# A change to a kernel

A Trainium2 kernel in raw Bass. Each change is traced through the code before it is run; then its result is given, and at the end why.

## The inputs

From the reference program:

~~~python
kernel_name = 'mk_hybrid_d1_jaxref_r4_32e7fc'
~~~

The reference program's inputs, by name, type and shape:

~~~text
L0_attn_a_x: float32 [4, 512, 512]
L0_attn_a_w_in: float32 [6144, 512]
L0_attn_a_w_out: float32 [512, 2048]
L0_attn_b_Wqa: float32 [512, 384]
L0_attn_b_Wqb: float32 [384, 2048]
L0_attn_b_Wkva: float32 [512, 192]
L0_attn_b_Wkvb: float32 [128, 3072]
L0_attn_b_Wo: float32 [2048, 512]
L0_ffn_gate_w: float32 [512, 8]
L0_ffn_w1: float32 [8, 512, 256]
L0_ffn_b1: float32 [8, 256]
L0_ffn_w2: float32 [8, 256, 512]
L0_ffn_b2: float32 [8, 512]
L0_ffn_shared_w1: float32 [512, 512]
L0_ffn_shared_b1: float32 [512]
L0_ffn_shared_w2: float32 [512, 512]
L0_ffn_shared_b2: float32 [512]
~~~

## The kernel

This version passes the check below. Parts that the changes do not touch are left out, as marked.

~~~python
from contextlib import ExitStack
import numpy as np
import concourse.bass as bass
from concourse import mybir
F32 = mybir.dt.float32
F32R = mybir.dt.float32r
ALU = mybir.AluOpType
ACT = mybir.ActivationFunctionType
AX = mybir.AxisListType
P = 128
D = 512
KD = D // P
B = 4
S = 512
NT = S // P
H = 16
DH = 128
HALF = 64
QUARTER = 32
KQ = 3
E = 8
NE = E + 2
HF = 256
KH = HF // P
SCALE = float(DH) ** -0.5
EPS = 1e-5
BIG = 1.0e30
FLT_MAX = 3.0e38
HI, LO = 0, 1
PT_AT = [0, 512, 1152, 1024]
PT_MOV = [(0, 0, 512), (512, 128, 384), (1152, 256, 256), (896, 256, 256)]
PT_ZERO = 896
PT_COLS = 1408
S_AT = [0, 128, 384, 768]
S_COLS = 1280
def product(nc, out, hi, lo, mov_hi, mov_lo, first, last):
    nc.tensor.matmul(out, hi, mov_hi, start=first, stop=False)
    nc.tensor.matmul(out, hi, mov_lo, start=False, stop=False)
    return nc.tensor.matmul(out, lo, mov_hi, start=False, stop=last)
def constants(nc, pool, m):
    nc.gpsimd.memset(m.ident[:, :], 0.0).then_inc(m.const_set, 1)
# ... lines 42 to 54 left out
CONSTS = 4 + E + 2 + 2
def norm_bank(m, r, t):
    return m.bank[(6 if r == 0 else 3) + t % 2]
def norm_stats_vector(nc, dve, m, n, r, b):
    c = B * r + b
    for t in range(NT):
        nc.vector.bn_stats(m.stats[:, b, t, :], m.x[:, b * NT + t, :]).then_inc(n.stats_done, 1)
    for t in range(NT):
        dve.wait_ge(n.stats_done, c * NT + t + 1)
        nc.vector.bn_aggr(m.moments[:, b, t, :], m.stats[:, b, t, :]).then_inc(n.moments_done, 1)
    dve.wait_ge(n.moments_done, NT * (c + 1))
    nc.vector.tensor_scalar_add(m.var[:, b, :], m.moments[:, b, :, 1], EPS).then_inc(n.var_done, 1)
    square, product_, factor = (m.newt[:, b, i, :] for i in range(3))
    dve.wait_ge(n.root_done, c + 1)
    nc.vector.reciprocal(m.rstd0[:, b, :], m.root[:, b, :]).then_inc(n.newton, 1)
    dve.wait_ge(n.newton, 5 * c + 1)
    nc.vector.tensor_tensor(square, m.rstd0[:, b, :], m.rstd0[:, b, :], ALU.mult).then_inc(n.newton, 1)
    dve.wait_ge(n.newton, 5 * c + 2)
    nc.vector.tensor_tensor(product_, square, m.var[:, b, :], ALU.mult).then_inc(n.newton, 1)
    dve.wait_ge(n.newton, 5 * c + 3)
    nc.vector.tensor_scalar(factor, product_, -0.5, 1.5, ALU.mult, ALU.add).then_inc(n.newton, 1)
    dve.wait_ge(n.newton, 5 * c + 4)
    nc.vector.tensor_tensor(m.rstd[:, b, :], m.rstd0[:, b, :], factor, ALU.mult).then_inc(n.newton, 1)
    dve.wait_ge(n.newton, 5 * c + 5)
def normalise(nc, dve, m, n, r, b, t):
    done = NT * (B * r + b) + t
    if done >= 2:
        dve.wait_ge(n.turned, done - 1)
    nc.vector.tensor_scalar(m.xn[:, t % 2, :], m.x[:, b * NT + t, :], m.moments[:, b, t, 0:1],
                            m.rstd[:, b, t:t + 1], ALU.subtract, ALU.mult).then_inc(n.normed, 1)
def norm_start_vector(nc, dve, m, n, r, b):
    normalise(nc, dve, m, n, r, b, 0)
    normalise(nc, dve, m, n, r, b, 1)
def norm_tile_vector(nc, dve, m, n, r, b, t):
    dve.wait_ge(n.xt_hi, NT * (B * r + b) + t + 1)
    at = (slice(None), b, slice(None), slice(t * P, t * P + P))
    nc.vector.tensor_tensor(m.xT[LO][at], norm_bank(m, r, t)[:, :].rearrange("p (k n) -> p k n", k=KD),
                            m.xT[HI][at].bitcast(F32), ALU.subtract).then_inc(n.xt_lo, 1)
    if t + 2 < NT:
        normalise(nc, dve, m, n, r, b, t + 2)
def norm_root_scalar(nc, act, m, n, r, b):
    act.wait_ge(n.var_done, B * r + b + 1)
    nc.scalar.activation(m.root[:, b, :], m.var[:, b, :], ACT.Sqrt).then_inc(n.root_done, 1)
def norm_tile_scalar(nc, act, m, n, r, b, t):
    act.wait_ge(n.turned, NT * (B * r + b) + t + 1)
    nc.scalar.activation(m.xT[HI][:, b, :, t * P:t * P + P],
                         norm_bank(m, r, t)[:, :].rearrange("p (k n) -> p k n", k=KD),
                         ACT.Copy).then_inc(n.xt_hi, 1)
def norm_tile_tensor(nc, pe, m, n, r, b, t):
    done = NT * (B * r + b) + t
    pe.wait_ge(n.normed, done + 1)
    if done >= 2:
        pe.wait_ge(n.xt_lo, done - 1)
    for k in range(KD):
        last = nc.tensor.transpose(norm_bank(m, r, t)[:, k * P:k * P + P],
                                   m.xn[:, t % 2, k * P:k * P + P], m.ident[:, :])
    last.then_inc(n.turned, 1)
OPEN = -1
def nothing(*_):
    pass
def scores_of(m, t):
    n = max(256, (t + 1) * P)
    return m.bank[max(t - 1, 0)][:, (256 if t == 1 else 0):(256 if t == 1 else 0) + n], n
def attend_tensor(nc, pe, m, a, mla, input_ready, first=nothing, after=nothing):
    parts = 3
    def keys(b):
        return (m.xT[HI][:, b, KQ, :], m.xT[LO][:, b, KQ, :]) if mla else (m.k[HI][:, :], m.k[LO][:, :])
    def scores(u, b):
        pe.wait_ge(a.q_lo, u + 1)
        pe.wait_ge(a.k_lo, u + 1)
        k_hi, k_lo = keys(b)
        for t in range(NT):
            out, n = scores_of(m, t)
            at = slice(t * P, t * P + P)
            product(nc, out, m.q[HI][:, at], m.q[LO][:, at], k_hi[:, 0:n], k_lo[:, 0:n],
                    True, True).then_inc(a.scores_done, 1)
    def turn(u):
        pe.wait_ge(a.probs_ready, NT * (u + 1))
        for group in ((0,), (1,), (3, 2)):
            col = 0
            for j in group:
                for t in range(j, NT):
                    last = nc.tensor.transpose(m.bank[min(j, 2)][:, col:col + P],
                                               m.s[:, S_AT[t] + j * P:S_AT[t] + j * P + P], m.ident[:, :])
                    col += P
            last.then_inc(a.pt_done, 1)
    def times_v(u):
        pe.wait_ge(a.v_lo, u + 1)
        for j in range(NT):
            if j < 3:
                pe.wait_ge(a.pt_lo, 3 * u + j + 1)
            src, q0, n = PT_MOV[j]
            at = slice(j * DH, j * DH + DH)
            last = product(nc, m.bank[5][:, q0:q0 + n], m.v[HI][:, at], m.v[LO][:, at],
                           m.pt_hi[:, src:src + n], m.pt_lo[:, src:src + n], j == 0, j == NT - 1)
        last.then_inc(a.av_done, 1)
    def output(v, slot, tiles):
        if tiles[0] == 0:
            pe.wait_ge(a.o_lo, v + 1)
        for t in tiles:
            ge(pe, a.y_added, NT * v + t - 1)
            at = slice(t * P, t * P + P)
            product(nc, m.bank[6 + t % 2][:, :], m.o[HI][:, at], m.o[LO][:, at],
                    m.wo[HI][:, slot, :], m.wo[LO][:, slot, :], True, True).then_inc(a.y_done, 1)
    def project_q(s, h, b):
# ... lines 160 to 166 left out
        else:
            ge(pe, a.vt_copied, s)
        kn = KQ if mla else KD
        for k in range(kn):
            at = slice(k * DH, k * DH + DH)
# ... lines 172 to 187 left out
    def project_v(s, h, b):
        if b == 0:
            pe.wait_ge(a.w_lo, parts * h + 3)
        pe.wait_ge(a.q_lo, s + 1)
        for k in range(KD):
            at = slice(1024 + k * DH, 1024 + k * DH + DH)
            last = product(nc, m.bank[3][:, :], m.w[HI][:, at], m.w[LO][:, at],
                           m.xT[HI][:, b, k, :], m.xT[LO][:, b, k, :], k == 0, k == KD - 1)
        last.then_inc(a.proj_done, 1)
    def combine(s, h):
        pe.wait_ge(a.w_lo, parts * h + 3)
        pe.wait_ge(a.nope_out, s + 1)
        pe.wait_ge(a.rope_out, s + 1)
        product(nc, m.bank[3][:, :], m.w[HI][:, 576:576 + DH], m.w[LO][:, 576:576 + DH],
                m.w[HI][:, 1024:1536], m.w[LO][:, 1024:1536], True, True).then_inc(a.combined, 1)
    def turn_v(s):
        pe.wait_ge(a.vt_copied, s + 1)
        pe.wait_ge(a.k_lo, s + 1)
        for t in range(NT):
            last = nc.tensor.transpose(m.bank[4][:, t * DH:t * DH + DH], m.vt[:, t * P:t * P + P], m.ident[:, :])
        last.then_inc(a.v_turned, 1)
    def step(h, b, n1, n2, new=True, hook=nothing):
        s = 4 * h + b
        u, v = s - 1, s - 2
        bu, slot = (b - 1) % B, (h if b >= 2 else h - 1) % 2
        if n1:
            scores(u, bu)
        if isinstance(h, int) and h == 0:
            input_ready(b)
        if new and mla:
            project_q(s, h, b)
        if n2:
            if b == 2:
                pe.wait_ge(a.wo_lo, h + 1)
            output(v, slot, (0, 1))
        if new and not mla:
            project_q(s, h, b)
        hook(b, 0)
        if n1:
            turn(u)
        if new:
            project_k(s, h, b)
            hook(b, 1)
            if not mla:
                project_v(s, h, b)
                hook(b, 2)
            elif b == 0:
                combine(s, h)
        if n2 and mla:
            output(v, slot, (2, 3))
        if n1:
            times_v(u)
        if n2 and not mla:
            output(v, slot, (2, 3))
        if new and not mla:
            turn_v(s)
        hook(b, 3)
# ... lines 245 to 252 left out
    step(H, 0, True, True, new=False)
    after(1)
    step(H, 1, False, True, new=False)
def attend_scalar(nc, act, m, a, mla, free, first=nothing, mid=nothing, after=nothing):
    parts = weight_parts(mla)
    proj = 2 if mla else 3
# ... lines 259 to 286 left out
    def exps(u, b):
        for t in range(NT):
            act.wait_ge(a.masked, NT * u + t + 1)
            at = m.s[:, S_AT[t]:S_AT[t] + (t + 1) * P]
            nc.scalar.activation(at, at, ACT.Exp, bias=m.top[:, b, t:t + 1], scale=-1.0,
                                 accum_out=m.rowsum[:, b, t:t + 1]).then_inc(a.probs_ready, 1)
    def probs_hi(u):
        for g, (dst, n, src) in enumerate(((0, 512, 0), (512, 384, 1), (1024, 384, 2))):
            act.wait_ge(a.pt_done, 3 * u + g + 1)
            nc.scalar.activation(m.pt_hi[:, dst:dst + n], m.bank[src][:, 0:n], ACT.Copy).then_inc(a.pt_hi, 1)
    def step(h, b, n1, new=True, mid=None, hook=nothing):
        s = 4 * h + b
        u, bu = s - 1, (b - 1) % B
# ... lines 300 to 322 left out
        if new:
            act.wait_ge(a.proj_done, proj * s + 2)
            if mla:
                nc.scalar.activation(m.xT[HI][0:HALF, b, KQ, :], m.bank[4][0:HALF, :], ACT.Copy).then_inc(a.k_hi, 1)
                if b == 0:
                    act.wait_ge(a.combined, h + 1)
# ... lines 329 to 365 left out
    step(H, 0, True, new=False, mid=lambda: mid(1))
    after(1)
def attend_vector(nc, dve, m, a, mla, first=nothing, mid=nothing, after=nothing):
    proj = 2 if mla else 3
    def mask_and_max(u, b):
        for t in range(NT):
            out, _ = scores_of(m, t)
            n = (t + 1) * P
            nc.vector.tensor_tensor_reduce(
                out=m.s[:, S_AT[t]:S_AT[t] + n], in0=out[:, 0:n], in1=m.mask[:, S - n:S], scale=-SCALE,
                scalar=FLT_MAX, op0=ALU.add, op1=ALU.min, accum_out=m.top[:, b, t:t + 1]).then_inc(a.masked, 1)
    def add_output(v, b, tiles):
        for t in tiles:
            dve.wait_ge(a.y_done, NT * v + t + 1)
            xt = m.x[:, b * NT + t, :]
            nc.vector.scalar_tensor_tensor(out=xt, in0=m.bank[6 + t % 2][:, :], scalar=m.inv[:, b, t:t + 1],
                                           in1=xt, op0=ALU.mult, op1=ALU.add).then_inc(a.y_added, 1)
    def probs_lo(u):
        for g, (dst, n, src) in enumerate(((0, 512, 0), (512, 384, 1), (1024, 384, 2))):
            dve.wait_ge(a.pt_hi, 3 * u + g + 1)
            nc.vector.tensor_tensor(m.pt_lo[:, dst:dst + n], m.bank[src][:, 0:n],
                                    m.pt_hi[:, dst:dst + n].bitcast(F32), ALU.subtract).then_inc(a.pt_lo, 1)
    def rest(out, bank, hi, done):
        return nc.vector.tensor_tensor(out, bank, hi.bitcast(F32), ALU.subtract).then_inc(done, 1)
    def step(h, b, n1, n2, new=True, mid=None, hook=nothing):
        s = 4 * h + b
        u, v, bu, bv = s - 1, s - 2, (b - 1) % B, (b - 2) % B
        if n1:
            dve.wait_ge(a.scores_done, NT * (u + 1))
        if n2:
            nc.vector.reciprocal(m.inv[:, bv, :], m.rowsum[:, bv, :]).then_inc(a.inverted, 1)
        if n1:
            mask_and_max(u, bu)
        if new and mla:
            dve.wait_ge(a.proj_done, proj * s + 1)
            ge(dve, a.rope_added, s)
            rotate(nc, m, m.bank[3]).then_inc(a.rope_out, 1)
        if n2:
            dve.wait_ge(a.inverted, v + 1)
            add_output(v, bv, (0, 1))
        if mid:
            mid()
        hook(b, OPEN)
        if new and not mla:
            dve.wait_ge(a.q_hi, s + 1)
            rest(m.q[LO][:, :], m.bank[3][:, :], m.q[HI][:, :], a.q_lo)
        hook(b, 0)
        if n1:
            probs_lo(u)
        if new:
            dve.wait_ge(a.k_hi, s + 1)
            if mla:
                rest(m.xT[LO][0:HALF, b, KQ, :], m.bank[4][0:HALF, :], m.xT[HI][0:HALF, b, KQ, :], a.k_lo)
                if b == 0:
                    dve.wait_ge(a.wo_hi, h + 1)
                    flat = m.bank[3][:, :].rearrange("p (a n) -> p a n", a=1)
                    rest(m.wo[LO][:, one(h % 2), :], flat, m.wo[HI][:, one(h % 2), :], a.wo_lo)
            else:
                rest(m.k[LO][:, :], m.bank[4][:, :], m.k[HI][:, :], a.k_lo)
            hook(b, 1)
            hook(b, 2)
        if n2:
            add_output(v, bv, (2, 3))
        if n1:
            dve.wait_ge(a.o_hi, u + 1)
            rest(m.o[LO][:, :], m.bank[5][:, :], m.o[HI][:, :], a.o_lo)
        if new and not mla:
            dve.wait_ge(a.v_hi, s + 1)
            rest(m.v[LO][:, :], m.bank[4][:, :], m.v[HI][:, :], a.v_lo)
        hook(b, 3)
# ... lines 436 to 440 left out
    for b in range(B):
        step(H - 1, b, True, True, mid=(lambda: mid(0)) if b == B - 1 else None)
    after(0)
    step(H, 0, True, True, new=False, mid=lambda: mid(1))
    after(1)
    step(H, 1, False, True, new=False)
def weight_parts(mla):
    if mla:
        return ((0, 384), (0, 384)), ((384, 576), (512, 704)), ((0, 512), (1024, 1536))
    return tuple(((512 * i, 512 * i + 512),) * 2 for i in range(3))
def attend_gpsimd(nc, pool, m, a, mla):
    def rest_w(h, part):
        pool.wait_ge(a.w_hi, 3 * h + part + 1)
        src, dst = weight_parts(mla)[part]
        at = slice(dst[0], dst[1])
        raw = m.wo_raw if mla and part == 2 else m.w_raw
        nc.gpsimd.tensor_tensor(m.w[LO][:, at], raw[:, src[0]:src[1]], m.w[HI][:, at].bitcast(F32),
                                ALU.subtract).then_inc(a.w_lo, 1)
    def rest_wo(h):
        pool.wait_ge(a.wo_hi, h + 1)
        at = one(h % 2)
        nc.gpsimd.tensor_tensor(m.wo[LO][:, at, :], m.wo_raw[:, 0:D].rearrange("p (a n) -> p a n", a=1),
                                m.wo[HI][:, at, :].bitcast(F32), ALU.subtract).then_inc(a.wo_lo, 1)
    def head(h):
        if not mla or isinstance(h, int) and h == 0:
            for part in range(3):
                rest_w(h, part)
        if not mla:
            rest_wo(h)
            return
        for b in range(B):
            s = 4 * h + b
            pool.wait_ge(a.rope_out, s + 1)
            ge(pool, a.q_lo, s)
            ge(pool, a.v_lo, s)
            if b == 0:
                pool.wait_ge(a.w_lo, 3 * (h + 1))
            nc.gpsimd.tensor_tensor(m.qf[HALF:P, :], m.ra[HALF:P, :], m.rb[HALF:P, :],
                                    ALU.add).then_inc(a.rope_added, 1)
            ahead = b == B - 1 and not last_head(h)
            if ahead:
                pool.wait_ge(a.rope_added, s + 1)
                rest_w(h + 1, 0)
            pool.wait_ge(a.q_hi, s + 1)
            nc.gpsimd.tensor_tensor(m.q[LO][:, :], m.qf[:, :], m.q[HI][:, :].bitcast(F32),
                                    ALU.subtract).then_inc(a.q_lo, 1)
            if ahead:
                rest_w(h + 1, 1)
                rest_w(h + 1, 2)
            pool.wait_ge(a.v_hi, s + 1)
            nc.gpsimd.tensor_tensor(m.v[LO][:, :], m.ctok[:, b, :], m.v[HI][:, :].bitcast(F32),
                                    ALU.subtract).then_inc(a.v_lo, 1)
    head(0)
    with pool.Fori(1, H - 1 if mla else H) as h:
        head(h)
    if mla:
        head(H - 1)
def load_head(sp, m, a, w_dram, wo_dram, h):
    sp.dma_start(m.w_raw[:, 0:w_dram.shape[2]], w_dram[one(h), :, :].rearrange("h p n -> p (h n)")).then_inc(a.w_loaded, 16)
    sp.dma_start(m.wo_raw[:, 0:D], wo_dram[one(h), :, :].rearrange("h p n -> p (h n)")).then_inc(a.wo_loaded, 16)
def attend_sync(nc, sp, m, a, mla, w_dram, wo_dram):
    with sp.Fori(1, H) as h:
        sp.wait_ge(a.w_lo, 3 * h)
        if not mla:
            sp.wait_ge(a.wo_lo, h)
        load_head(sp, m, a, w_dram, wo_dram, h)
def last_head(h):
    return isinstance(h, int) and h == H - 1
def one(i):
    return slice(i, i + 1) if isinstance(i, int) else bass.ds(i, 1)
def ge(eng, sem, value):
    if not isinstance(value, int) or value > 0:
        eng.wait_ge(sem, value)
def rotate(nc, m, bank):
    e, o = HALF, HALF + QUARTER
    nc.vector.tensor_tensor(m.ra[e:P, :], bank[e:P, :], m.rope[e:P, 0, :], ALU.mult)
    nc.vector.tensor_tensor(m.rb[e:o, :], bank[o:P, :], m.rope[o:P, 1, :], ALU.mult)
    return nc.vector.tensor_tensor(m.rb[o:P, :], bank[e:o, :], m.rope[e:o, 1, :], ALU.mult)
LATENT_BANK = [0, 1, 2, 5, 6]
def latent_tensor(nc, pe, m, l, input_ready, first):
    for b in range(B):
        input_ready(b)
        for c in range(KQ + 2):
            if b == 0 and c == 0:
                pe.wait_ge(l.w_lo, 1)
            if b == 0 and c == KQ:
                pe.wait_ge(l.w_lo, 2)
            if b:
                if c <= KQ:
                    pe.wait_ge(l.lo, (KQ + 1) * (b - 1) + c + 1)
                else:
                    pe.wait_ge(l.rope_out, b)
            for k in range(KD):
                at = slice(k * 384 + c * P, k * 384 + c * P + P) if c < KQ else \
                    slice(k * 192 + HALF * (c - KQ), k * 192 + HALF * (c - KQ) + P)
                w = m.w if c < KQ else m.wo1
                last = product(nc, m.bank[LATENT_BANK[c]][:, :], w[HI][:, at], w[LO][:, at],
                               m.xT[HI][:, b, k, :], m.xT[LO][:, b, k, :], k == 0, k == KD - 1)
            last.then_inc(l.done, 1)
            if c:
                first(b, c - 1)
        pe.wait_ge(l.ckv_out, b + 1)
        ge(pe, l.tok_out, b)
        for t in range(NT):
            last = nc.tensor.transpose(m.bank[7][:, t * P:t * P + P], m.ckv32[:, t * P:t * P + P], m.ident[:, :])
        last.then_inc(l.tok_done, 1)
    pe.wait_ge(l.lo, (KQ + 1) * B)
    pe.wait_ge(l.rope_lo, B)
def latent_scalar(nc, act, m, l, f, first):
    act.wait_ge(l.w_loaded, 16)
    act.wait_ge(f.up_done, KH * B * NE)
    nc.scalar.activation(m.w[HI][:, :], m.w_raw[:, :], ACT.Copy).then_inc(l.w_hi, 1)
    act.wait_ge(l.wkva_loaded, 16)
    act.wait_ge(f.y_done, NT * B * NE)
    nc.scalar.activation(m.wo1[HI][:, 0:768], m.wo_raw[:, 0:768], ACT.Copy).then_inc(l.w_hi, 1)
    for b in range(B):
        for i in range(OPEN, NT):
            first(b, i)
        act.wait_ge(l.done, (KQ + 2) * b + KQ + 1)
        nc.scalar.activation(m.ckv32[:, :], m.bank[5][:, :], ACT.Copy).then_inc(l.ckv_out, 1)
        act.wait_ge(l.done, (KQ + 2) * (b + 1))
        for c in range(KQ + 1):
            out = m.xT[HI][:, b, c, :] if c < KQ else m.ckv[HI][:, b, :]
            nc.scalar.activation(out, m.bank[LATENT_BANK[c]][:, :], ACT.Copy).then_inc(l.hi, 1)
        act.wait_ge(l.rope_added, b + 1)
        nc.scalar.activation(m.xT[HI][HALF:P, b, KQ, :], m.qf[HALF:P, :], ACT.Copy).then_inc(l.rope_hi, 1)
        act.wait_ge(l.tok_done, b + 1)
        nc.scalar.activation(m.ctok[:, b, :], m.bank[7][:, :], ACT.Copy).then_inc(l.tok_out, 1)
def latent_vector(nc, dve, m, l, first):
    for b in range(B):
        for i in range(OPEN, NT):
            first(b, i)
        dve.wait_ge(l.done, (KQ + 2) * (b + 1))
        ge(dve, l.rope_added, b)
        rotate(nc, m, m.bank[6]).then_inc(l.rope_out, 1)
        for c in range(KQ + 1):
            dve.wait_ge(l.hi, (KQ + 1) * b + c + 1)
            lo, hi = (m.xT[LO][:, b, c, :], m.xT[HI][:, b, c, :]) if c < KQ else (m.ckv[LO][:, b, :], m.ckv[HI][:, b, :])
            nc.vector.tensor_tensor(lo, m.bank[LATENT_BANK[c]][:, :], hi.bitcast(F32), ALU.subtract).then_inc(l.lo, 1)
def latent_gpsimd(nc, pool, m, l):
# ... lines 581 to 583 left out
    for b in range(B):
# ... lines 585 to 590 left out
        pool.wait_ge(l.rope_hi, b + 1)
        nc.gpsimd.tensor_tensor(m.xT[LO][HALF:P, b, KQ, :], m.qf[HALF:P, :],
                                m.xT[HI][HALF:P, b, KQ, :].bitcast(F32), ALU.subtract).then_inc(l.rope_lo, 1)
    pool.wait_ge(l.rope_lo, B)
CHAIN = 23
GAP = 14
GROUP = 32
BIAS_ROWS = 3 * GROUP
def gate_vector(nc, dve, m, g, b):
    count = [CHAIN * b]
    def then(op):
        count[0] += 1
        op.then_inc(g.chain, 1)
        dve.wait_ge(g.chain, count[0])
    def wide(x):
        return x[:, :].rearrange("p (n a) -> p n a", a=1).to_broadcast([P, NT, E])
    def first_of_largest(top, pick):
        then(nc.vector.tensor_reduce(top[:, :], m.logits[:, :, :], axis=AX.X, op=ALU.max))
        then(nc.vector.tensor_tensor(pick[:, :, :], m.logits[:, :, :], wide(top), ALU.is_equal))
        then(nc.vector.tensor_tensor(pick[:, :, :], pick[:, :, :], m.ramp[:, :, :], ALU.mult))
        then(nc.vector.tensor_reduce(m.rank[:, :], pick[:, :, :], axis=AX.X, op=ALU.max))
        then(nc.vector.tensor_tensor(pick[:, :, :], pick[:, :, :], wide(m.rank), ALU.is_equal))
# ... lines 613 to 636 left out
Y_BANK = [2, 5, 6, 7]
def expert_tensor(nc, pe, m, f, g, input_ready, first=nothing, after=nothing):
    def up(s, e, b, hook=nothing):
        if b == 0:
            pe.wait_ge(f.w1_lo, e + 1)
        for j in range(KH):
# ... lines 643 to 648 left out
            hook(j)
    def down(u, half, hook=nothing, biases=None):
        pe.wait_ge(f.h_lo, KH * (u + 1))
        if biases is not None:
# ... lines 653 to 674 left out
    def turn_logits(b):
        pe.wait_ge(g.lt_out, b + 1)
        ge(pe, g.gt_out, b)
        for t in range(NT):
            last = nc.tensor.transpose(m.bank[4][:, t * 2 * E:t * 2 * E + 2 * E], m.lt[:, t * P:t * P + P],
                                       m.ident[0:2 * E, 0:2 * E])
        last.then_inc(g.logits_done, 1)
    def turn_gates(b):
        pe.wait_ge(g.chain, CHAIN * (b + 1))
        for t in range(NT):
            last = nc.tensor.transpose(m.bank[4][0:BIAS_ROWS, t * P:t * P + P], m.packed[:, t, :].bitcast(F32),
                                       m.ident[:, :])
        last.then_inc(g.gt_done, 1)
    def step(e, b, biases=None):
        s = B * e + b
        up(s, e, b)
        if b == 1:
            pe.wait_ge(f.w2_lo, e + 1)
        down(s - 1, (b - 1) % 2, biases=biases)
    for b in range(B):
        input_ready(b)
        up(b, 0, b, hook=lambda j: first(b, j))
        if b:
            if b == 1:
                pe.wait_ge(f.w2_lo, 1)
            down(b - 1, (b - 1) % 2, hook=lambda t: first(b, 2 + t // 2) if t % 2 else None)
        else:
            first(b, 2)
            first(b, 3)
    for b in range(B):
        s = B + b
        logits(b)
        up(s, 1, b, hook=lambda j: None if j else turn_logits(b))
        if b == 1:
            pe.wait_ge(f.w2_lo, 2)
        down(s - 1, (b - 1) % 2, biases=b - 1 if b else None)
        turn_gates(b)
    for b in range(B):
        step(2, b, biases=None if b else B - 1)
    with pe.Fori(3, NE - 1) as e:
        for b in range(B):
            step(e, b)
    for b in range(B):
        step(NE - 1, b)
        if b >= 2:
            after(b - 2)
    down(B * NE - 1, 1)
def split_w1(nc, act, m, f, e):
    act.wait_ge(f.w1_loaded, 16 * e + 16)
    nc.scalar.activation(m.w[HI][:, 0:KD * HF], m.w_raw[:, 0:KD * HF], ACT.Copy).then_inc(f.w1_hi, 1)
    nc.scalar.activation(m.bias[:, :], m.b1[:, one(e), :], ACT.Copy).then_inc(f.bias_set, 1)
def expert_scalar(nc, act, m, f, g, a, first=nothing, mid=nothing, after=nothing):
    def step(e, b, n1, gates=False, hook=nothing):
        s = B * e + b
        hook(b, OPEN)
        if b == 0 and n1:
            act.wait_ge(f.up_done, KH * s)
            split_w1(nc, act, m, f, e)
        if gates:
            act.wait_ge(g.lt_done, b + 1)
            nc.scalar.activation(m.lt[:, :], m.bank[3][0:2 * E, :], ACT.Copy).then_inc(g.lt_out, 1)
        act.wait_ge(f.bias_set, e + 1)
        for j in range(KH):
            act.wait_ge(f.up_done, KH * s + j + 1)
            ge(act, f.h_lo, KH * s - KH + j + 1)
            nc.scalar.activation(m.hid[:, j, :], m.bank[j][:, :], ACT.Gelu,
                                 bias=m.bias[:, j:j + 1]).then_inc(f.gelu_done, 1)
            act.wait_ge(f.gelu_done, KH * s + j + 1)
            if j == 0 and not (isinstance(e, int) and s < 2):
                act.wait_ge(f.y_done, NT * (s - 1))
            nc.scalar.activation(m.h[HI][:, b % 2, j, :], m.hid[:, j, :], ACT.Copy).then_inc(f.h_hi, 1)
            hook(b, j)
        hook(b, 2)
        hook(b, 3)
        if gates:
            act.wait_ge(g.chain, CHAIN * b + GAP)
            nc.scalar.activation(m.gap_exp[:, :], m.gap[:, :], ACT.Exp).then_inc(g.exp_done, 1)
        if b == 0:
            act.wait_ge(f.w2_loaded, 16 * e + 16)
            if n1:
                act.wait_ge(f.y_done, NT * s)
            else:
                act.wait_ge(a.y_done, NT * B * H)
            nc.scalar.activation(m.wo[HI][:, :, :], m.wo_raw[:, :].rearrange("p (k n) -> p k n", k=KH), ACT.Copy).then_inc(f.w2_hi, 1)
        if gates:
            act.wait_ge(g.gt_done, b + 1)
            nc.scalar.activation(m.gt[:, :], m.bank[4][0:BIAS_ROWS, :], ACT.Copy).then_inc(g.gt_out, 1)
    for b in range(B):
        step(0, b, False, hook=first)
    for b in range(B):
        step(1, b, True, gates=True)
    with act.Fori(2, NE - 1) as e:
        for b in range(B):
            step(e, b, True)
    for b in range(B):
        step(NE - 1, b, True)
        if b >= 2:
            mid(b - 2)
            after(b - 2)
def expert_vector(nc, dve, m, f, g, first=nothing, mid=nothing, after=nothing):
    def add(u, b, e, tiles=range(NT)):
        for t in tiles:
            dve.wait_ge(f.y_done, NT * u + t + 1)
            xt = m.x[:, b * NT + t, :]
            nc.vector.scalar_tensor_tensor(out=xt, in0=m.bank[Y_BANK[t]][:, :], scalar=m.gates[:, b * NT + t, one(e)],
                                           in1=xt, op0=ALU.mult, op1=ALU.add).then_inc(f.y_added, 1)
    def step(e, b, n1, gates=False, hook=nothing):
        s = B * e + b
        hook(b, OPEN)
        for j in range(KH):
            dve.wait_ge(f.h_hi, KH * s + j + 1)
            nc.vector.tensor_tensor(m.h[LO][:, b % 2, j, :], m.hid[:, j, :], m.h[HI][:, b % 2, j, :].bitcast(F32),
                                    ALU.subtract).then_inc(f.h_lo, 1)
            hook(b, j)
        if gates:
            gate_vector(nc, dve, m, g, b)
        if n1:
            add(s - 1, (b - 1) % B, e if b else e - 1, (0, 1))
        hook(b, 2)
        if n1:
            add(s - 1, (b - 1) % B, e if b else e - 1, (2, 3))
        hook(b, 3)
    for b in range(B):
        step(0, b, b >= 1, hook=first)
    for b in range(B):
        step(1, b, True, gates=True)
    with dve.Fori(2, NE - 1) as e:
        for b in range(B):
            step(e, b, True)
    for b in range(B):
        step(NE - 1, b, True)
        if b >= 2:
            mid(b - 2)
            after(b - 2)
    add(B * NE - 1, B - 1, NE - 1)
def expert_gpsimd(nc, pool, m, f):
    def expert(e):
        n = KD * HF
        pool.wait_ge(f.w1_hi, e + 1)
        nc.gpsimd.tensor_tensor(m.w[LO][:, 0:n], m.w_raw[:, 0:n], m.w[HI][:, 0:n].bitcast(F32),
                                ALU.subtract).then_inc(f.w1_lo, 1)
        pool.wait_ge(f.w2_hi, e + 1)
        nc.gpsimd.tensor_tensor(m.wo[LO][:, :, :], m.wo_raw[:, :].rearrange("p (k n) -> p k n", k=KH),
                                m.wo[HI][:, :, :].bitcast(F32), ALU.subtract).then_inc(f.w2_lo, 1)
    expert(0)
    with pool.Fori(1, NE) as e:
        expert(e)
def expert_sync(nc, sp, m, f, a, w1, w2):
    def expert(e, first):
        if first:
            sp.wait_ge(a.w_lo, 3 * H)
            sp.wait_ge(a.wo_lo, H)
        else:
            sp.wait_ge(f.w1_lo, e)
        sp.dma_start(m.w_raw[:, 0:KD * HF], w1[one(e), :, :].rearrange("e p n -> p (e n)")).then_inc(f.w1_loaded, 16)
        if not first:
            sp.wait_ge(f.w2_lo, e)
        sp.dma_start(m.wo_raw[:, :], w2[one(e), :, :].rearrange("e p n -> p (e n)")).then_inc(f.w2_loaded, 16)
    expert(0, True)
    with sp.Fori(1, NE) as e:
        expert(e, False)
class NormSems:
    def __init__(self, sem):
# ... lines 838 to 846 left out
class AttendSems:
    def __init__(self, sem, mla):
# ... lines 849 to 871 left out
        self.y_done = sem("y_done")
        self.y_added = sem("y_added")
        self.projections = 2 if mla else 3
        if mla:
# ... lines 876 to 899 left out
    def __init__(self, sem):
        self.lt_done = sem("lt_done")
        self.lt_out = sem("lt_out")
        self.logits_done = sem("logits_done")
        self.chain = sem("chain")
        self.exp_done = sem("exp_done")
        self.gt_done = sem("gt_done")
        self.gt_out = sem("gt_out")
# ... lines 908 to 921 left out
        self.y_added = sem("y_added")
class Buffers:
    pass
def program(nc, x_in, wa, woa, wqa, wkva, wb, wob, rope, gate, w1, b1, w2, b2, out):
    with ExitStack() as ctx:
        def sb(name, shape, dt=F32):
            return ctx.enter_context(nc.sbuf_tensor(name, shape, dt))
        def pair(name, shape):
            return [sb(name + "_hi", shape, F32R), sb(name + "_lo", shape, F32R)]
        def named(prefix):
            return lambda name: ctx.enter_context(nc.semaphore(f"{prefix}_{name}"))
# ... lines 933 to 955 left out
        m.inv = sb("inv", [P, B, NT])
        m.stats = sb("stats", [P, B, NT, 6])
        m.moments = sb("moments", [P, B, NT, 2])
        m.var, m.root, m.rstd0, m.rstd = (sb(n, [P, B, NT]) for n in ("var", "root", "rstd0", "rstd"))
        m.newt = sb("newt", [P, B, 3, NT])
        m.ckv = pair("ckv", [P, B, S])
# ... lines 962 to 967 left out
        m.gw = sb("gw", [P, KD, 2 * E], F32R)
        m.b1 = sb("b1", [P, NE, KH])
        m.bias = sb("bias", [P, KH])
        m.b2 = sb("b2", [BIAS_ROWS, D], F32R)
# ... lines 972 to 974 left out
        m.packed = sb("packed", [P, NT, BIAS_ROWS], F32R)
        m.gates = sb("gates", [P, B * NT, NE])
        m.ramp, m.logits, m.pick1, m.pick2 = (sb(n, [P, NT, E]) for n in ("ramp", "logits", "pick1", "pick2"))
        m.top1, m.top2, m.rank, m.gap, m.gap_exp = (sb(n, [P, NT]) for n in ("top1", "top2", "rank", "gap", "gap_exp"))
        m.bank = [ctx.enter_context(nc.psum_tensor(f"bank{i}", [P, 512], F32)) for i in range(8)]
        m.const_set = ctx.enter_context(nc.semaphore("const_set"))
        x_loaded = [ctx.enter_context(nc.semaphore(f"x_loaded{b}")) for b in range(B)]
        small_loaded, m.gw_split, m.b2_split, stored = (
            ctx.enter_context(nc.semaphore(n)) for n in ("small_loaded", "gw_split", "b2_split", "stored"))
        SMALL = 16 * 5
        n = NormSems(named("norm"))
        a1, a2 = AttendSems(named("attn"), False), AttendSems(named("mla"), True)
        lat = LatentSems(named("latent"))
        g = [GateSems(named(f"gate{i}")) for i in range(2)]
        f = [ExpertSems(named(f"expert{i}")) for i in range(2)]
        A_END, F_END = NT * B * H, NT * B * NE
        block = ctx.enter_context(nc.Block())
        @block.sync
        def _(sp):
            def load_x(b):
                sp.dma_start(m.x[:, b * NT:(b + 1) * NT, :],
                             x_in[b, :, :].rearrange("(t p) d -> p t d", p=P)).then_inc(x_loaded[b], 16)
            load_x(0)
            load_head(sp, m, a1, wa, woa, 0)
            for b in range(1, B):
                load_x(b)
            sp.dma_start(m.gw_raw[:, :, :], gate).then_inc(small_loaded, 16)
            sp.dma_start(m.b1[:, :, :], b1).then_inc(small_loaded, 16)
            sp.dma_start(m.b2_raw, b2).then_inc(small_loaded, 16)
            sp.dma_start(m.rope[HALF:P, 0, :], rope[0, :, :]).then_inc(small_loaded, 16)
            sp.dma_start(m.rope[HALF:P, 1, :], rope[1, :, :]).then_inc(small_loaded, 16)
            attend_sync(nc, sp, m, a1, False, wa, woa)
            expert_sync(nc, sp, m, f[0], a1, w1, w2)
            sp.wait_ge(f[0].w1_lo, NE)
            sp.dma_start(m.w_raw[:, :], wqa).then_inc(lat.w_loaded, 16)
            sp.wait_ge(f[0].w2_lo, NE)
            sp.dma_start(m.wo_raw[:, 0:768], wkva).then_inc(lat.wkva_loaded, 16)
            sp.wait_ge(lat.w_lo, 2)
            load_head(sp, m, a2, wb, wob, 0)
            attend_sync(nc, sp, m, a2, True, wb, wob)
            expert_sync(nc, sp, m, f[1], a2, w1, w2)
            for b in range(B):
                sp.wait_ge(f[1].y_added, F_END - NT * (B - 1 - b))
                sp.dma_start(out[b, :, :].rearrange("(t p) d -> p t d", p=P),
                             m.x[:, b * NT:(b + 1) * NT, :]).then_inc(stored, 16)
            sp.wait_ge(stored, 16 * B)
        @block.gpsimd
        def _(pool):
            constants(nc, pool, m)
            attend_gpsimd(nc, pool, m, a1, False)
            pool.wait_ge(m.gw_split, 1)
            nc.gpsimd.tensor_tensor(m.gw[:, :, E:2 * E], m.gw_raw[:, :, :], m.gw[:, :, 0:E].bitcast(F32),
                                    ALU.subtract).then_inc(m.gw_split, 1)
            expert_gpsimd(nc, pool, m, f[0])
            latent_gpsimd(nc, pool, m, lat)
            attend_gpsimd(nc, pool, m, a2, True)
            pool.wait_ge(a2.q_lo, B * H)
            expert_gpsimd(nc, pool, m, f[1])
        def woven(r, start, tile):
            def first(b, i):
                if r == 0 and b == 1:
                    if i in (OPEN, 2):
                        start(2 if i == OPEN else 3)
                    if i >= 0:
                        for t in (0, 1):
                            tile(2 + i // 2, 2 * (i % 2) + t)
                elif b == 0 or (r and b == 1):
                    later = b + 1 if r == 0 else b + 2
                    if i == OPEN:
                        start(later)
                    else:
                        tile(later, i)
            return first
        @block.scalar
        def _(act):
            def root(r):
                return lambda b: norm_root_scalar(nc, act, m, n, r, b)
            def tile(r):
                return lambda b, t: norm_tile_scalar(nc, act, m, n, r, b, t)
            def tiles(r):
                return lambda b: [tile(r)(b, t) for t in range(NT)]
            def behind_attention(r, a, e):
                def after(i):
                    if i == 0:
                        act.wait_ge(a.proj_done, a.projections * B * H)
                        split_w1(nc, act, m, e, 0)
                    tiles(r)(i)
                return after
            root(0)(0)
            tiles(0)(0)
            attend_scalar(nc, act, m, a1, False, nothing, woven(0, root(0), tile(0)), root(1), behind_attention(1, a1, f[0]))
            act.wait_ge(small_loaded, SMALL)
            nc.scalar.activation(m.gw[:, :, 0:E], m.gw_raw[:, :, :], ACT.Copy).then_inc(m.gw_split, 1)
            nc.scalar.activation(m.b2[:, :], m.b2_raw, ACT.Copy).then_inc(m.b2_split, 1)
            expert_scalar(nc, act, m, f[0], g[0], a1, woven(1, root(1), tile(1)), root(2), tiles(2))
            latent_scalar(nc, act, m, lat, f[0], woven(2, root(2), tile(2)))
            attend_scalar(nc, act, m, a2, True, lambda i: act.wait_ge(lat.done, (KQ + 2) * B), nothing, root(3),
                          behind_attention(3, a2, f[1]))
            expert_scalar(nc, act, m, f[1], g[1], a2, woven(3, root(3), tile(3)))
        @block.vector
        def _(dve):
            def stats(r):
                return lambda b: norm_stats_vector(nc, dve, m, n, r, b)
            def tile(r):
                return lambda b, t: norm_tile_vector(nc, dve, m, n, r, b, t)
            def start(r):
                def opened(b):
                    if r == 0:
                        dve.wait_ge(x_loaded[b], 16)
                    stats(r)(b)
                    norm_start_vector(nc, dve, m, n, r, b)
                return opened
            def tiles(r):
                def after(b):
                    norm_start_vector(nc, dve, m, n, r, b)
                    for t in range(NT):
                        tile(r)(b, t)
                return after
            dve.wait_ge(x_loaded[0], 16)
            stats(0)(0)
            tiles(0)(0)
            dve.wait_ge(m.const_set, CONSTS)
            attend_vector(nc, dve, m, a1, False, woven(0, start(0), tile(0)), stats(1), tiles(1))
            dve.wait_ge(m.b2_split, 1)
            second = slice(GROUP, GROUP + E + 1)
            nc.vector.tensor_tensor(m.b2[second, :], m.b2_raw[second, :], m.b2[second, :].bitcast(F32),
                                    ALU.subtract).then_inc(m.b2_split, 1)
            expert_vector(nc, dve, m, f[0], g[0], woven(1, start(1), tile(1)), stats(2), tiles(2))
            latent_vector(nc, dve, m, lat, woven(2, start(2), tile(2)))
            dve.wait_ge(small_loaded, SMALL)
            attend_vector(nc, dve, m, a2, True, nothing, stats(3), tiles(3))
            expert_vector(nc, dve, m, f[1], g[1], woven(3, start(3), tile(3)))
        @block.tensor
        def _(pe):
            def tile(r):
                return lambda b, t: norm_tile_tensor(nc, pe, m, n, r, b, t)
            def ready(r):
                return lambda b: pe.wait_ge(n.xt_lo, NT * (B * r + b + 1))
            def ready_and_banks(b):
                ready(0)(b if b < 2 else B - 1)
            def behind(r, bank_free):
                def after(i):
                    if i == 0:
                        bank_free()
                    for t in range(NT):
                        tile(r)(i, t)
                return after
            def a1_banks():
                pe.wait_ge(a1.vt_copied, B * H)
                pe.wait_ge(a1.v_lo, B * H)
            def a2_banks():
                pe.wait_ge(a2.nope_out, B * H)
                pe.wait_ge(a2.rope_out, B * H)
                pe.wait_ge(a2.k_lo, B * H)
            pe.wait_ge(m.const_set, CONSTS)
            for t in range(NT):
                tile(0)(0, t)
            attend_tensor(nc, pe, m, a1, False, ready_and_banks, woven(0, nothing, tile(0)), behind(1, a1_banks))
            expert_tensor(nc, pe, m, f[0], g[0], ready(1), woven(1, nothing, tile(1)),
                          behind(2, lambda: pe.wait_ge(g[0].gt_out, B)))
            latent_tensor(nc, pe, m, lat, ready(2), woven(2, nothing, tile(2)))
            attend_tensor(nc, pe, m, a2, True, nothing, nothing, behind(3, a2_banks))
            expert_tensor(nc, pe, m, f[1], g[1], ready(3), woven(3, nothing, tile(3)))
def kernel(**inputs):
    import concourse.bacc as bacc
    from concourse.bass_utils import run_bass_kernel_spmd
    def arr(name):
        return np.asarray(inputs[name])
    def tiles(w, cols):
        return w.reshape(-1, P, cols).transpose(1, 0, 2)
    c = np.ascontiguousarray
    w_in = arr("L0_attn_a_w_in").reshape(H, 3, DH, KD, P).transpose(0, 4, 1, 3, 2).reshape(H, P, 3 * KD * DH)
    wo_a = arr("L0_attn_a_w_out").T.reshape(H, DH, D)
    turned = np.concatenate([np.arange(0, HALF, 2), np.arange(1, HALF, 2)])
    order = np.concatenate([np.arange(HALF), HALF + turned])
    wqb = arr("L0_attn_b_Wqb").reshape(KQ, P, H, DH)[:, :, :, order].transpose(2, 1, 0, 3).reshape(H, P, KQ * DH)
    wkvb = arr("L0_attn_b_Wkvb").reshape(P, H, HALF + DH)
    wb = np.concatenate([wqb, wkvb[:, :, :HALF].transpose(1, 0, 2), wkvb[:, :, HALF:].transpose(1, 2, 0)], axis=2)
    wkva = arr("L0_attn_b_Wkva")[:, np.concatenate([np.arange(P), P + turned])]
    wob = arr("L0_attn_b_Wo").reshape(H, DH, D)
    sw1, sb1, sw2 = arr("L0_ffn_shared_w1"), arr("L0_ffn_shared_b1"), arr("L0_ffn_shared_w2")
    w1 = np.concatenate([sw1.reshape(D, 2, HF).transpose(1, 0, 2), arr("L0_ffn_w1")])
    w1 = w1.reshape(NE, KD, P, HF).transpose(0, 2, 1, 3).reshape(NE, P, KD * HF)
    b1 = np.concatenate([sb1.reshape(2, HF), arr("L0_ffn_b1")]).reshape(NE, KH, P).transpose(2, 0, 1)
    w2 = np.concatenate([sw2.reshape(2, HF, D), arr("L0_ffn_w2")])
    w2 = w2.reshape(NE, KH, P, D).transpose(0, 2, 1, 3).reshape(NE, P, KH * D)
    b2 = np.concatenate([arr("L0_ffn_shared_b2")[None], arr("L0_ffn_b2")])
    b2 = np.tile(np.concatenate([b2, np.zeros((GROUP - E - 1, D), np.float32)]), (3, 1))
    inv_freq = (1.0 / np.float32(10000.0) ** (np.arange(QUARTER, dtype=np.float32) * np.float32(2.0 / HALF))).astype(np.float32)
    freqs = inv_freq[:, None] * np.arange(S, dtype=np.float32)[None, :]
    rope = np.stack([np.concatenate([np.cos(freqs), np.cos(freqs)]), np.concatenate([np.sin(freqs), -np.sin(freqs)])]).astype(np.float32)
    arrays = {
        "x_in": c(arr("L0_attn_a_x")), "wa": c(w_in), "woa": c(wo_a),
        "wqa": c(tiles(arr("L0_attn_b_Wqa"), 384).reshape(P, -1)), "wkva": c(tiles(wkva, 192).reshape(P, -1)),
        "wb": c(wb), "wob": c(wob), "rope": c(rope), "gate": c(tiles(arr("L0_ffn_gate_w"), E)),
        "w1": c(w1), "b1": c(b1), "w2": c(w2), "b2": c(b2),
    }
    nc = bacc.Bacc("TRN2", target_bir_lowering=False, num_devices=1)
    args = [nc.dram_tensor("dram_" + k, v.shape, mybir.dt.from_np(v.dtype), kind="ExternalInput").ap() for k, v in arrays.items()]
    args.append(nc.dram_tensor("dram_out", (B, S, D), F32, kind="ExternalOutput").ap())
    program(nc, *args)
    r = run_bass_kernel_spmd(nc, [{"dram_" + k: v for k, v in arrays.items()}], core_ids=[0])
    return r.results[0]["dram_out"]
~~~

## The check

Each version is built for the chip and then run in the instruction-level simulator with its race detector on. The run must end, and the outputs must be finite and agree with the reference within bounds. A version can fail by a data race, a semaphore race, a deadlock, NaN or inf, wrong values, a read of memory that it has not written, or a refusal by the build. The simulator fills memory that was never written with NaN and refuses most reads of bytes that still belong to an earlier tile.

## Change 1, to the kernel above

~~~diff
--- before.py
+++ after.py
@@ -86,12 +86,12 @@
     normalise(nc, dve, m, n, r, b, 0)
     normalise(nc, dve, m, n, r, b, 1)
 def norm_tile_vector(nc, dve, m, n, r, b, t):
+    if t + 2 < NT:
+        normalise(nc, dve, m, n, r, b, t + 2)
     dve.wait_ge(n.xt_hi, NT * (B * r + b) + t + 1)
     at = (slice(None), b, slice(None), slice(t * P, t * P + P))
     nc.vector.tensor_tensor(m.xT[LO][at], norm_bank(m, r, t)[:, :].rearrange("p (k n) -> p k n", k=KD),
                             m.xT[HI][at].bitcast(F32), ALU.subtract).then_inc(n.xt_lo, 1)
-    if t + 2 < NT:
-        normalise(nc, dve, m, n, r, b, t + 2)
 def norm_root_scalar(nc, act, m, n, r, b):
     act.wait_ge(n.var_done, B * r + b + 1)
     nc.scalar.activation(m.root[:, b, :], m.var[:, b, :], ACT.Sqrt).then_inc(n.root_done, 1)
@@ -517,12 +517,14 @@
     nc.vector.tensor_tensor(m.rb[e:o, :], bank[o:P, :], m.rope[o:P, 1, :], ALU.mult)
     return nc.vector.tensor_tensor(m.rb[o:P, :], bank[e:o, :], m.rope[e:o, 1, :], ALU.mult)
 LATENT_BANK = [0, 1, 2, 5, 6]
-def latent_tensor(nc, pe, m, l, input_ready, first):
+def latent_tensor(nc, pe, m, l, f, input_ready, first):
     for b in range(B):
         input_ready(b)
         for c in range(KQ + 2):
             if b == 0 and c == 0:
                 pe.wait_ge(l.w_lo, 1)
+            if b == 0 and c == KQ - 1:
+                pe.wait_ge(f.y_added, NT * B * NE)
             if b == 0 and c == KQ:
                 pe.wait_ge(l.w_lo, 2)
             if b:
@@ -767,9 +769,8 @@
         for b in range(B):
             step(e, b, True)
     for b in range(B):
-        step(NE - 1, b, True)
+        step(NE - 1, b, True, hook=lambda b, i: mid(b - 2) if b >= 2 and i == OPEN else None)
         if b >= 2:
-            mid(b - 2)
             after(b - 2)
 def expert_vector(nc, dve, m, f, g, first=nothing, mid=nothing, after=nothing):
     def add(u, b, e, tiles=range(NT)):
@@ -801,10 +802,13 @@
     with dve.Fori(2, NE - 1) as e:
         for b in range(B):
             step(e, b, True)
-    for b in range(B):
-        step(NE - 1, b, True)
+    def last_hook(b, i):
+        if b >= 2 and i == OPEN:
+            dve.wait_ge(f.y_added, NT * (B * (NE - 1) + b - 1))
+            mid(b - 2)
+    for b in range(B):
+        step(NE - 1, b, True, hook=last_hook)
         if b >= 2:
-            mid(b - 2)
             after(b - 2)
     add(B * NE - 1, B - 1, NE - 1)
 def expert_gpsimd(nc, pool, m, f):
@@ -1030,20 +1034,32 @@
             attend_gpsimd(nc, pool, m, a2, True)
             pool.wait_ge(a2.q_lo, B * H)
             expert_gpsimd(nc, pool, m, f[1])
-        def woven(r, start, tile):
+        places = {(1, i): (0, i) for i in range(NT)}
+        places.update({(2, t): (1, t // 2) for t in range(NT)})
+        places.update({(3, t): (1, 2 + t // 2) for t in range(NT)})
+        later = dict(zip([(2, t) for t in range(NT)] + [(3, t) for t in range(NT)],
+                         [(0, 3), (1, 0), (1, 1), (1, 2), (1, 3), (2, 0), (2, 1), (2, 2)]))
+        def woven(r, stats, start, tile):
             def first(b, i):
-                if r == 0 and b == 1:
-                    if i in (OPEN, 2):
-                        start(2 if i == OPEN else 3)
-                    if i >= 0:
-                        for t in (0, 1):
-                            tile(2 + i // 2, 2 * (i % 2) + t)
-                elif b == 0 or (r and b == 1):
-                    later = b + 1 if r == 0 else b + 2
-                    if i == OPEN:
-                        start(later)
-                    else:
-                        tile(later, i)
+                if r == 0:
+                    if b == 0 and i == OPEN:
+                        stats(1)
+                        start(1)
+                    if b == 1 and i == OPEN:
+                        stats(2)
+                        start(2)
+                    if b == 1 and i == 2:
+                        stats(3)
+                        start(3)
+                elif i == OPEN and b < 2:
+                    stats(b + 2)
+                    if b == 0:
+                        start(2)
+                for (batch, t), place in (later if r else places).items():
+                    if place == (b, i):
+                        tile(batch, t)
+                        if r and (batch, t) == (2, NT - 1):
+                            start(3)
             return first
         @block.scalar
         def _(act):
@@ -1062,48 +1078,50 @@
                 return after
             root(0)(0)
             tiles(0)(0)
-            attend_scalar(nc, act, m, a1, False, nothing, woven(0, root(0), tile(0)), root(1), behind_attention(1, a1, f[0]))
+            attend_scalar(nc, act, m, a1, False, nothing, woven(0, root(0), nothing, tile(0)), root(1), behind_attention(1, a1, f[0]))
             act.wait_ge(small_loaded, SMALL)
             nc.scalar.activation(m.gw[:, :, 0:E], m.gw_raw[:, :, :], ACT.Copy).then_inc(m.gw_split, 1)
             nc.scalar.activation(m.b2[:, :], m.b2_raw, ACT.Copy).then_inc(m.b2_split, 1)
-            expert_scalar(nc, act, m, f[0], g[0], a1, woven(1, root(1), tile(1)), root(2), tiles(2))
-            latent_scalar(nc, act, m, lat, f[0], woven(2, root(2), tile(2)))
+            expert_scalar(nc, act, m, f[0], g[0], a1, woven(1, root(1), nothing, tile(1)), root(2), tiles(2))
+            latent_scalar(nc, act, m, lat, f[0], woven(2, root(2), nothing, tile(2)))
             attend_scalar(nc, act, m, a2, True, lambda i: act.wait_ge(lat.done, (KQ + 2) * B), nothing, root(3),
                           behind_attention(3, a2, f[1]))
-            expert_scalar(nc, act, m, f[1], g[1], a2, woven(3, root(3), tile(3)))
+            expert_scalar(nc, act, m, f[1], g[1], a2, woven(3, root(3), nothing, tile(3)))
         @block.vector
         def _(dve):
             def stats(r):
-                return lambda b: norm_stats_vector(nc, dve, m, n, r, b)
+                def measured(b):
+                    if r == 0:
+                        dve.wait_ge(x_loaded[b], 16)
+                    norm_stats_vector(nc, dve, m, n, r, b)
+                return measured
+            def start(r):
+                return lambda b: norm_start_vector(nc, dve, m, n, r, b)
+            def both(r):
+                def begun(b):
+                    stats(r)(b)
+                    start(r)(b)
+                return begun
             def tile(r):
                 return lambda b, t: norm_tile_vector(nc, dve, m, n, r, b, t)
-            def start(r):
-                def opened(b):
-                    if r == 0:
-                        dve.wait_ge(x_loaded[b], 16)
-                    stats(r)(b)
-                    norm_start_vector(nc, dve, m, n, r, b)
-                return opened
             def tiles(r):
                 def after(b):
-                    norm_start_vector(nc, dve, m, n, r, b)
                     for t in range(NT):
                         tile(r)(b, t)
                 return after
-            dve.wait_ge(x_loaded[0], 16)
-            stats(0)(0)
+            both(0)(0)
             tiles(0)(0)
             dve.wait_ge(m.const_set, CONSTS)
-            attend_vector(nc, dve, m, a1, False, woven(0, start(0), tile(0)), stats(1), tiles(1))
+            attend_vector(nc, dve, m, a1, False, woven(0, stats(0), start(0), tile(0)), both(1), tiles(1))
             dve.wait_ge(m.b2_split, 1)
             second = slice(GROUP, GROUP + E + 1)
             nc.vector.tensor_tensor(m.b2[second, :], m.b2_raw[second, :], m.b2[second, :].bitcast(F32),
                                     ALU.subtract).then_inc(m.b2_split, 1)
-            expert_vector(nc, dve, m, f[0], g[0], woven(1, start(1), tile(1)), stats(2), tiles(2))
-            latent_vector(nc, dve, m, lat, woven(2, start(2), tile(2)))
+            expert_vector(nc, dve, m, f[0], g[0], woven(1, stats(1), start(1), tile(1)), both(2), tiles(2))
+            latent_vector(nc, dve, m, lat, woven(2, stats(2), start(2), tile(2)))
             dve.wait_ge(small_loaded, SMALL)
-            attend_vector(nc, dve, m, a2, True, nothing, stats(3), tiles(3))
-            expert_vector(nc, dve, m, f[1], g[1], woven(3, start(3), tile(3)))
+            attend_vector(nc, dve, m, a2, True, nothing, both(3), tiles(3))
+            expert_vector(nc, dve, m, f[1], g[1], woven(3, stats(3), start(3), tile(3)))
         @block.tensor
         def _(pe):
             def tile(r):
@@ -1129,12 +1147,12 @@
             pe.wait_ge(m.const_set, CONSTS)
             for t in range(NT):
                 tile(0)(0, t)
-            attend_tensor(nc, pe, m, a1, False, ready_and_banks, woven(0, nothing, tile(0)), behind(1, a1_banks))
-            expert_tensor(nc, pe, m, f[0], g[0], ready(1), woven(1, nothing, tile(1)),
+            attend_tensor(nc, pe, m, a1, False, ready_and_banks, woven(0, nothing, nothing, tile(0)), behind(1, a1_banks))
+            expert_tensor(nc, pe, m, f[0], g[0], ready(1), woven(1, nothing, nothing, tile(1)),
                           behind(2, lambda: pe.wait_ge(g[0].gt_out, B)))
-            latent_tensor(nc, pe, m, lat, ready(2), woven(2, nothing, tile(2)))
+            latent_tensor(nc, pe, m, lat, f[0], ready(2), woven(2, nothing, nothing, tile(2)))
             attend_tensor(nc, pe, m, a2, True, nothing, nothing, behind(3, a2_banks))
-            expert_tensor(nc, pe, m, f[1], g[1], ready(3), woven(3, nothing, tile(3)))
+            expert_tensor(nc, pe, m, f[1], g[1], ready(3), woven(3, nothing, nothing, tile(3)))
 def kernel(**inputs):
     import concourse.bacc as bacc
     from concourse.bass_utils import run_bass_kernel_spmd
~~~

### Trace

1. Hunks in order.
   - `norm_tile_vector`: `normalise(t + 2)` moves ahead of the `n.xt_hi` wait. Touches `m.xn`, `n.turned`, `n.normed`.
   - `latent_tensor`: takes `f`; a wait on `f.y_added >= NT * B * NE` is added at b=0, c=2 (bank 2).
   - `expert_scalar`: `mid(b-2)` moves from after the step to its OPEN hook.
   - `expert_vector`: the same move, with a wait on `f.y_added` first.
   - `woven`: new signature, with tables `places` (r=0) and `later` (r>=1). Touches norm banks 6 and 7 (r=0) or 3 and 4 (r>=1), `m.xT`, `m.xn`.
   - Scalar block: `stats` is `root(r)`, `start` is `nothing`.
   - Vector block: stats and start are split; `both` is used as `mid`; `tiles` no longer starts the norm.
   - Tensor block: `nothing` twice, and `f[0]` handed to the latent phase.

2. `norm_tile_vector`. For tile index d, `normalise` of d+2 waits `n.turned >= d+1`, so tile d has been read from `xn[t % 2]` before that slot is overwritten. Could the earlier wait close a cycle? Turning tile d needs `n.normed >= d+1`, issued earlier, and `n.xt_lo >= d-1`, which is tile d-2, also earlier on the vector queue. Neither depends on this tile's `xt_lo`. No cycle.

3. `woven` for r=0. Old code at b=1: i=0 gave (2,0),(2,1); i=1 (2,2),(2,3); i=2 (3,0),(3,1); i=3 (3,2),(3,3). `places` gives (2,t) at (1,t//2) and (3,t) at (1,2+t//2), the same list in the same dict order; (1,i) stays at (0,i). Starts at (0,OPEN), (1,OPEN) and (1,2) precede their tiles, and `measured` keeps the `x_loaded[b]` wait. `nothing(*_)` takes any argument. Equivalent.

4. `later` for r>=1. Tile places: (2,0) at (0,3); (2,1),(2,2),(2,3) at (1,0),(1,1),(1,2); (3,0) at (1,3); (3,1),(3,2),(3,3) at (2,0),(2,1),(2,2). Does each batch finish before its consumer? In `expert_tensor`, `input_ready(2)` precedes `up(2, ...)`, after the last of batch 2 at (1,2); `input_ready(3)` comes after (2,2). The vector `start(3)` runs right after tile (2,3) and before (3,0). Its `normalise` calls wait for tiles (2,2) and (2,3) turned, both already passed by that tile's `xt_hi` wait. Consistent on all three engines.

5. Expert weaving, blocking order. At (0,3) tensor turns (2,0) after `up(0)`; vector `start(2)` ran at (0,OPEN). At b=1, j=0: `up` group 0, then tile (2,1); scalar does its `h_hi` for j=0, then copies (2,1); vector does `h_lo`, then tile (2,1), normalising (2,3). At (1,2) tensor has issued down tiles 0 and 1 of u=0, which is all `add(0, ..., (0, 1))` needs before vector reaches hook (1,2). At (1,3), (3,0) is already normalised. At b=2: scalar waits `f.y_done >= 4` at s=2, met by down(0) from step 1. Tensor at (2,0) needs (3,1), normalised by `start(3)`; (2,1) needs (3,2), normalised inside tile (3,0); (2,2) needs (3,3), normalised inside tile (3,1). The bodies of `up` and `down` are partly left out; the printed lambdas show the hook places. No circular wait among the printed lines.

6. Does a late normalise read an x already updated? Batch 2 is fully normalised by (1,0), while `add(2)` to batch 2 comes in step b=3. Batch 3's last normalise is at (2,0), and its first add is in step(1,0). Order on the vector queue is safe.

7. PSUM in expert, after attention. Earlier, tile (2,0) came right after `up` j=0, and its `n.normed` wait proved that vector had finished the attention adds. Now it comes at (0,3). Which writes come between? Only `up(0)` on banks 0 and 1, whose `probs_lo` reads are closed for tensor by `pe.wait_ge(a.pt_lo, ...)` (groups 0 and 1) in `times_v`. Banks 2, 5, 6, 7 are first written by `down(0)` at b=1, after the `n.normed` wait at (0,3), which stands behind every attention add. Closed.

8. PSUM in latent. Here `down(B*NE - 1)` leaves banks 2, 5, 6, 7 to be read by the final `add`. Latent c=0 and c=1 write banks 0 and 1: `l.w_lo >= 1` follows `w_hi`, a scalar instruction behind the last Gelu reads on a strict FIFO engine. c=2 writes bank 2, and tile (2,0) no longer comes earlier. The new wait `f.y_added >= 160` sits exactly there; the total is 4 tiles × 40 steps = 160. Could it hang? Tensor issued the last `down` before latent, and vector reaches the last `add` after `after(1)`, which needs only tensor tiles already issued. It is met.

9. Latent weaving. Vector and scalar run all `first(b, i)` before the batch's `l.done` wait. At b=0 they need (2,0), turned by tensor at c=4 through `first(b, c - 1)`, after `then_inc(l.done, 1)`; tensor needs only `l.w_lo` and `y_added` there. At b=1 tensor's c waits use `l.lo` and `l.rope_out` of batch 0, which vector finished before entering b=1. `root(3)` on scalar at (1,OPEN) follows scalar's batch 0 work, which needs `tok_done` 1; tensor gives that after `ckv_out` 1. `latent_gpsimd` is partly left out, but its interplay is per batch as before. At b=2, tiles (3,1) to (3,3) use c=1..3, and b=3 has none. Norm banks 3 and 4 do not meet `LATENT_BANK` or bank 7.

10. Expert `mid`. At OPEN of step(NE-1,b) the vector has issued adds through u = 36+b-2, count NT*(36+b-1). The added wait names NT*(B*9+b-1): for b=2, 148; for b=3, 152. Batch b-2's last add is u = 36+b-2, so x is final, and the wait closes the same-engine read after write that the Trainium skill's Vector page warns of. Root: vector waits `n.root_done`; scalar issues it at its own OPEN, having ended step b-1, which needs only `up_done`, earlier `h_lo` and earlier `y_done`. Counts c=8 then 9 stay in order.

11. `both` as `mid` normalises early. For r=2, b=0: d=32 and 33 wait `turned >= 31` and 32, all from r=1. For b=1: d=36, 37 wait 35 and 36; vector's `after(0)` already waited `xt_hi` 36, which needs turned 36. In `attend_vector`, `mid(1)` for r=1 follows `after(0)` in the same way (19 and 20). `xn` then holds unread tiles across the step, and no other printed normalise comes between. `tiles` no longer starts, and each use has `both` ahead: none starts twice, none is missed. `both(0)(0)` replaces the opening pair.

12. Python names: `later` is now read from the enclosing scope and is not assigned inside `first`; `last_hook` closes over `dve`, `f`, `mid`; for f[1] `mid` is `nothing`. All resolve.

13. Weighing: no fault stands. The riskiest new access is latent c=2 writing bank 2 while the last expert add may be reading it, closed by `pe.wait_ge(f.y_added, NT * B * NE)`. The residual risk is in the left-out hook calls and bodies. The forecast is a pass.

Verdict before the run: it passes the check (chance of passing: 87 in 100).

### Result

The version passed the check.

## Why change 1 passed

A near version failed with a data race:

~~~text
RaceCondition: Single-core race (core 0)
READ(x) without proper synchronization with prior op WRITE(x) which is DVE instruction #1770, but this READ is only synchronized with DVE instructions through #1767.
Prior Instruction I-3463 : DVE TensorScalarPtr wait:S[expert0_y_done]>=145 out=[dt.float32@x_set:[[8192, 128], [1, 512]]] in=[dt.float32@bank2_set:[[512, 128], [1, 512]], dt.float32@gates_set+9:[[160, 128], [1, 1]], dt.float32@x_set:[[8192, 128], [1, 512]]] op0=AluOpType.mult reverse0=False op1=AluOpType.add reverse1=False apply_transpose=False is_tensor_scalar_addr=False is_scalar_tensor_tensor=True is_tensor_tensor_scan=False negate_second_output=False  update:S[expert0_y_added]++1
[cut]
~~~

From that version to this one:

~~~diff
--- before.py
+++ after.py
@@ -518,5 +518,5 @@
     return nc.vector.tensor_tensor(m.rb[o:P, :], bank[e:o, :], m.rope[e:o, 1, :], ALU.mult)
 LATENT_BANK = [0, 1, 2, 5, 6]
-def latent_tensor(nc, pe, m, l, input_ready, first):
+def latent_tensor(nc, pe, m, l, f, input_ready, first):
     for b in range(B):
         input_ready(b)
@@ -524,4 +524,6 @@
             if b == 0 and c == 0:
                 pe.wait_ge(l.w_lo, 1)
+            if b == 0 and c == KQ - 1:
+                pe.wait_ge(f.y_added, NT * B * NE)
             if b == 0 and c == KQ:
                 pe.wait_ge(l.w_lo, 2)
@@ -801,6 +803,10 @@
         for b in range(B):
             step(e, b, True)
-    for b in range(B):
-        step(NE - 1, b, True, hook=lambda b, i: mid(b - 2) if b >= 2 and i == OPEN else None)
+    def last_hook(b, i):
+        if b >= 2 and i == OPEN:
+            dve.wait_ge(f.y_added, NT * (B * (NE - 1) + b - 1))
+            mid(b - 2)
+    for b in range(B):
+        step(NE - 1, b, True, hook=last_hook)
         if b >= 2:
             after(b - 2)
@@ -1145,5 +1151,5 @@
             expert_tensor(nc, pe, m, f[0], g[0], ready(1), woven(1, nothing, nothing, tile(1)),
                           behind(2, lambda: pe.wait_ge(g[0].gt_out, B)))
-            latent_tensor(nc, pe, m, lat, ready(2), woven(2, nothing, nothing, tile(2)))
+            latent_tensor(nc, pe, m, lat, f[0], ready(2), woven(2, nothing, nothing, tile(2)))
             attend_tensor(nc, pe, m, a2, True, nothing, nothing, behind(3, a2_banks))
             expert_tensor(nc, pe, m, f[1], g[1], ready(3), woven(3, nothing, nothing, tile(3)))
~~~

The easiest break is `mid(b - 2)` moved to the OPEN hook of the last expert's steps. `mid` is `both(2)`, whose first instructions are `bn_stats` over `m.x[:, b * NT + t, :]`, issued right behind the adds that write that x.

The message names the writer: I-3463, waiting `expert0_y_done >= 145` with `bank2` and `gates_set+9`. That is NT*36 + 0 + 1, so u = 36, tile 0, batch 0, expert 9. The reader is not named; likely it is batch 0's first `bn_stats`, run by `mid(0)` at b = 2. It was ordered only through #1767, while the write is #1770.

The near version's hook called `mid` with no wait. This version puts `dve.wait_ge(f.y_added, NT * (B * (NE - 1) + b - 1))` first: 148 at b = 2, 152 at b = 3, each the count after the last add of batch b - 2. The deciding rule, from the Trainium skill's Vector engine page and the message alike, is that queue order does not make a same-engine read after write safe.

In the earlier kernel `mid` came after the whole step, whose `f.y_done` waits likely carried the order through `down`, partly left out. The near version also lacked the latent wait; its need alone was not run.

On a chip. No chip run of this version is shown, and a pass in the simulator leaves that open.

The trace in hindsight. The forecast was right. Step 10 decided it, with 148 and 152 correct.

False words:
- Step 8, "needs only tensor tiles already issued": `norm_tile_vector` also waits `n.xt_hi`, raised by scalar.
- Step 9, "tensor needs only l.w_lo and y_added there": `input_ready(0)` waits `n.xt_lo >= 36`, and tile (2,0) waits `n.normed >= 41` and `n.xt_lo >= 39`.
- Step 10, "needs only `up_done`, earlier `h_lo` and earlier `y_done`": before b = 3 scalar also waits `n.var_done` in the b = 2 hook and runs `after(0)`, waiting `n.turned` 33 to 36, besides `bias_set` and `gelu_done`.

All these waits are met. Steps 4, 5, 8 and 9 lean on left-out bodies of `expert_tensor`, `down` or `latent_gpsimd`. The pass settles their deadlock doubts in the simulator.

To carry over. When statistics of a buffer are moved up next to same-engine VectorE instructions that update it, check for a semaphore wait that counts the last update, and compute the count for each trip.
